# A change to a kernel

A Trainium2 kernel in raw Bass. Each change is traced through the code before it is run; then its result is given, and at the end why.

## The inputs

From the reference program:

~~~python
kernel_name = 'mk_hybrid_d2_jaxref_r8_0ae5a7'
~~~

The reference program's inputs, by name, type and shape:

~~~text
L0_attn_a_x: float32 [1, 2048, 128]
L0_attn_a_W_in: float32 [512, 128]
L0_attn_a_conv_w: float32 [256, 1, 4]
L0_attn_a_conv_b: float32 [256]
L0_attn_a_W_B: float32 [64, 256]
L0_attn_a_W_C: float32 [256, 64]
L0_attn_a_D_param: float32 [256]
L0_attn_a_W_out: float32 [128, 256]
L0_attn_a_ln_gamma: float32 [128]
L0_attn_a_ln_beta: float32 [128]
L0_attn_b_Wq: float32 [128, 128]
L0_attn_b_bq: float32 [128]
L0_attn_b_Wk: float32 [128, 128]
L0_attn_b_bk: float32 [128]
L0_attn_b_Wv: float32 [128, 128]
L0_attn_b_bv: float32 [128]
L0_attn_b_Wo: float32 [128, 128]
L0_attn_b_bo: float32 [128]
L0_attn_b_W1: float32 [128, 512]
L0_attn_b_b1: float32 [512]
L0_attn_b_W2: float32 [512, 128]
L0_attn_b_b2: float32 [128]
L0_attn_b_ln1_w: float32 [128]
L0_attn_b_ln1_b: float32 [128]
L0_attn_b_ln2_w: float32 [128]
L0_attn_b_ln2_b: float32 [128]
L0_ffn_Wr: float32 [128, 9]
L0_ffn_Wg: float32 [9, 128, 352]
L0_ffn_Wu: float32 [9, 128, 352]
L0_ffn_Wd: float32 [9, 352, 128]
L1_attn_a_Wq: float32 [128, 128]
L1_attn_a_Wk: float32 [128, 128]
L1_attn_a_Wv: float32 [128, 128]
L1_attn_a_Wo: float32 [128, 128]
L1_attn_b_bind_key: float32 [128]
L1_attn_b_unbind_key: float32 [128]
L1_attn_b_gate: float32 [1]
L1_attn_b_decay: float32 []
L1_ffn_norm1_w: float32 [128]
L1_ffn_norm2_w: float32 [128]
L1_ffn_wq: float32 [128, 128]
L1_ffn_wk: float32 [128, 128]
L1_ffn_wv: float32 [128, 128]
L1_ffn_wo: float32 [128, 128]
L1_ffn_router_w: float32 [128, 8]
L1_ffn_sh_gate: float32 [128, 256]
L1_ffn_sh_up: float32 [128, 256]
L1_ffn_sh_down: float32 [256, 128]
L1_ffn_e_gate: float32 [8, 128, 256]
L1_ffn_e_up: float32 [8, 128, 256]
L1_ffn_e_down: float32 [8, 256, 128]
~~~

## The kernel

This version passes the check below. Parts that the changes do not touch are left out, as marked.

~~~python
import concourse.bass as bass
from concourse import mybir
# ... lines 3 to 8 stand in the diff
AX = mybir.AxisListType
P = 128
N_TOK = 2048
D = 128
TILES = N_TOK // P
CHUNK = 512
CHUNKS = N_TOK // CHUNK
TPC = CHUNK // P
HEADS = 16
HD = D // HEADS
# ... lines 19 to 21 left out
D_FF = 512
# ... lines 23 to 25 left out
PARTS = 3
STACK = PARTS * PARTS * HD
SHIFT_AT = 96
UNIT = 1024
P_UNITS = 8
OUT_ROWS = 32
class Count:
    def __init__(self, sem):
        self.sem = sem
        self.at = 0
    def after(self, n):
        return self.sem, self.at + n
    def passed(self, n):
        self.at = self.at + n
class Core:
    def __init__(self, nc, ctx):
# ... lines 42 to 49 stand in the diff
        return self.counts[name]
class Chain:
    def __init__(self, engine, steps):
        self.engine = engine
        self.steps = steps
        self.n = 0
        self.offset = 0
    def mark(self, ins):
        ins.then_inc(self.steps.sem, 1)
        self.n += 1
    def link(self, ins):
        self.mark(ins)
        self.engine.wait_ge(*self.steps.after(self.offset + self.n))
def bank(c, n, width=CHUNK):
    return c.ps[:, n * CHUNK:n * CHUNK + width]
# ... lines 65 to 71 stand in the diff
    with nc.Block() as block:
        @block.gpsimd
        def _(pool):
# ... lines 75 to 92 left out
            for n, back in enumerate((128, 63)):
# ... lines 94 to 99 left out
                        keep(m, 2 * P, -P, 0, 1, MASKED)
                m = c.mask_k[:, n, :]
# ... lines 102 to 118 stand in the diff
                sp.dma_start(dst, src).then_inc(loaded.sem, 16)
                n_loaded[0] += 1
            load(c.x[:], c.i["L0_attn_a_x"].rearrange("b (t p) d -> p (b t) d", p=P))
            for name, dst in c.columns.items():
# ... lines 123 to 135 left out
            for n, name in enumerate(c.proj_names):
                load(c.proj[:, n, :], c.i[name])
            for s, name in enumerate(("bind", "unbind")):
                key = c.i[f"L1_attn_b_{name}_key"].rearrange("(o n) -> o n", o=1)
                for half in range(2):
# ... lines 141 to 147 stand in the diff
    eps = RMS_EPS if rms else LN_EPS
    chain_s = c.count("dve_chain")
# ... lines 150 to 154 left out
    links = [0]
    with nc.Block() as block:
        @block.vector
        def _(dve):
            chain = Chain(dve, chain_s)
# ... lines 160 to 164 left out
            if rms:
                chain.link(ins)
                chain.link(nc.vector.tensor_tensor(c.mean2[:], c.mv[:, :, 0], c.mv[:, :, 0], ALU.mult))
                ins = nc.vector.tensor_tensor(c.mv[:, :, 1], c.mv[:, :, 1], c.mean2[:], ALU.add)
# ... lines 169 to 179 left out
        def _(pool):
            pool.wait_ge(*stats_ready.after(1))
            pool.tensor_scalar(c.rstd[:], c.mv[:, :, 1], eps, None, ALU.add).then_inc(rstd_ready.sem, 1)
            pool.wait_ge(*rstd_ready.after(1))
            pool.tensor_tensor(c.rstd[:], c.rstd[:], c.minus_half[:], ALU.pow).then_inc(rstd_ready.sem, 1)
        if transpose:
            @block.tensor
            def _(pe):
                for t in range(TILES):
                    pe.wait_ge(*tile_ready.after(t + 1))
                    out = bank(c, t // TPC)[:, (t % TPC) * P:(t % TPC + 1) * P]
                    ins = nc.tensor.transpose(out, dst[:, t, :], c.ident[:])
                    if t % TPC == TPC - 1:
                        ins.then_inc(bank_ready.sem, 1)
            @block.scalar
            def _(act):
# ... lines 196 to 210 left out
def state_space_stage(c):
# ... lines 212 to 214 left out
    gate_taken = c.count("ss_gate_taken")
# ... lines 216 to 222 left out
    out_ready = c.count("ss_out_ready")
    added = c.count("ss_added")
    chain_s = c.count("dve_chain")
# ... lines 226 to 228 left out
    links = [0]
    with nc.Block() as block:
# ... lines 231 to 277 left out
        def _(dve):
            chain = Chain(dve, chain_s)
            chain.link(nc.vector.memset(c.decay[:], 0.95))
            for b in range(blocks):
# ... lines 282 to 284 left out
                for back in range(1, TAPS):
                    tail = c.conv[:, b, back:N_TOK]
                    ins = nc.vector.scalar_tensor_tensor(tail, xin[:, b, 0:N_TOK - back], c.conv_w[:, b, PAD - back:TAPS - back],
# ... lines 288 to 319 left out
def add_stage(c, dst, *terms, row=None, scale_row=None):
    nc = c.nc
    chain_s = c.count("dve_chain")
    links = [0]
    def along(r):
        return r.rearrange("p (o d) -> p o d", o=1).broadcast_to((P, TILES, D))
    with nc.Block() as block:
        @block.vector
        def _(dve):
            chain = Chain(dve, chain_s)
            for term in terms:
                if scale_row is not None:
                    chain.link(nc.vector.tensor_tensor(term[:], term[:], along(scale_row), ALU.mult))
                chain.link(nc.vector.tensor_tensor(dst[:], dst[:], term[:], ALU.add))
            if row is not None:
                chain.link(nc.vector.tensor_tensor(dst[:], dst[:], along(row), ALU.add))
            links[0] = chain.n
    chain_s.passed(links[0])
def hologram_stage(c):
# ... lines 339 to 347 left out
    out_ready = c.count("holo_out_ready")
    added = c.count("holo_added")
    with nc.Block() as block:
        @block.sync
        def _(sp):
            sp.dma_start(c.keys_dram, c.keys_twice[0:2, :]).then_inc(written.sem, 16)
            sp.wait_ge(*written.after(16))
            for s in range(2):
                src = bass.AP(c.keys_dram.tensor, s * 2 * D, [[1, D], [1, D]])
                sp.dma_start(c.circ[:, s, :], src).then_inc(circ_loaded.sem, 16)
        @block.scalar
        def _(act):
            nc.scalar.activation(c.decay[:], c.rows["L1_attn_b_decay"], ACT.Sigmoid).then_inc(decay_ready.sem, 1)
        @block.tensor
        def _(pe):
# ... lines 363 to 370 left out
            for t in range(TILES):
                ins = nc.tensor.matmul(bank(c, 4 + t // TPC)[:, (t % TPC) * P:(t % TPC + 1) * P],
                                       c.big[:, 0, t * P:(t + 1) * P], c.circ_a[:], start=True, stop=True)
                if t % TPC == TPC - 1:
                    ins.then_inc(out_ready.sem, 1)
        @block.vector
        def _(dve):
# ... lines 378 to 382 left out
            nc.vector.tensor_scalar(c.circ_a[:], bank(c, 2, P), c.rows["L1_attn_b_gate"], None, ALU.mult).then_inc(map_taken.sem, 1)
            dve.wait_ge(*decay_ready.after(1))
            nc.vector.tensor_tensor_scan(c.big[:, 0, :], c.decay[:, 0:1].broadcast_to((P, N_TOK)), c.ht[:], 0.0,
                                         ALU.mult, ALU.add).then_inc(scan_ready.sem, 1)
            for k in range(CHUNKS):
                dve.wait_ge(*out_ready.after(k + 1))
                tiles = c.h[:, k * TPC:(k + 1) * TPC, :]
                nc.vector.tensor_tensor(tiles, tiles, bank(c, 4 + k).rearrange("p (t d) -> p t d", d=D), ALU.add).then_inc(added.sem, 1)
# ... lines 391 to 393 left out
def project_stage(c, w, bq=None, bk=None, bv=None):
# ... lines 395 to 399 left out
    v_taken = c.count("proj_v_taken")
# ... lines 401 to 406 stand in the diff
        def _(pe):
            for n in range(2):
                for k in range(CHUNKS):
                    nc.tensor.matmul(bank(c, n * CHUNKS + k), c.proj[:, w + n, :], c.ht[:, k * CHUNK:(k + 1) * CHUNK],
                                     start=True, stop=True).then_inc(qk_ready.sem, 1)
            for t in range(TILES):
                if t % TPC == 0:
                    pe.wait_ge(*q_taken.after(2 * (t // TPC + 1)))
# ... lines 415 to 419 left out
        def _(act):
            for n, (b, taken) in enumerate(((bq, q_taken), (bk, k_taken))):
                for k in range(CHUNKS):
                    cols = slice(k * CHUNK, (k + 1) * CHUNK)
                    act.wait_ge(*qk_ready.after(n * CHUNKS + k + 1))
                    for out in (c.big[:, n, cols], c.parts[:, n, 0, cols]):
                        nc.scalar.activation(out, bank(c, n * CHUNKS + k), ACT.Identity,
                                             bias=b if b is not None else 0.0).then_inc(taken.sem, 1)
            for k in range(CHUNKS):
                act.wait_ge(*v_ready.after(k + 1))
                nc.scalar.activation(c.v[:, k * TPC:(k + 1) * TPC, :].rearrange("p t d -> p (t d)"), bank(c, k),
                                     ACT.Copy).then_inc(v_taken.sem, 1)
        @block.vector
        def _(dve):
            for n, (taken, split_done) in enumerate(((q_taken, q_split), (k_taken, k_split))):
                for k in range(CHUNKS):
                    cols = slice(k * CHUNK, (k + 1) * CHUNK)
                    x, part = c.big[:, n, cols], c.parts[:, n, :, cols]
                    dve.wait_ge(*taken.after(2 * (k + 1)))
                    nc.vector.tensor_tensor(x, x, part[:, 0, :], ALU.subtract).then_inc(split_done.sem, 1)
                    dve.wait_ge(*split_done.after(SPLIT_STEPS * k + 1))
                    nc.vector.tensor_copy(part[:, 1, :], x).then_inc(split_done.sem, 1)
                    dve.wait_ge(*split_done.after(SPLIT_STEPS * k + 2))
                    nc.vector.tensor_tensor(part[:, 2, :], x, part[:, 1, :], ALU.subtract).then_inc(split_done.sem, 1)
            if bv is not None:
# ... lines 445 to 450 stand in the diff
                for k in range(CHUNKS):
                    cols = slice(k * CHUNK, (k + 1) * CHUNK)
                    sp.wait_ge(*ready.after(SPLIT_STEPS * (k + 1)))
                    sp.dma_start(c.parts_dram[n, :, :, cols].rearrange("s p n -> p s n"), c.parts[:, n, :, cols])\
                        .then_inc(stored.sem, 16)
            sp.wait_ge(*stored.after(2 * CHUNKS * 16))
# ... lines 457 to 460 left out
    v_taken.passed(CHUNKS)
# ... lines 462 to 467 stand in the diff
    stack_copied = [c.count(f"head_stack_copied_{p}") for p in range(2)]
# ... lines 469 to 482 left out
    EXP_UNITS = TILES * N_TOK // UNIT if full else TILES * 2 * P // UNIT
    PV_STEPS = TILES if full else 1
    LOADS = 2 * PARTS
    COPIES = 2
    SMALL = 5
    def step_tensor(pe, p, i, with_max, with_exp):
        s = 2 * i + p
        def max_unit(w):
# ... lines 491 to 499 left out
            else:
                for j in range(2):
                    t = 2 * w + j
                    half = out[:, j * 2 * P:(j + 1) * 2 * P]
# ... lines 504 to 510 left out
        def exp_unit(u):
# ... lines 512 to 518 left out
            at = 2 * (u % 2)
            if full:
                kb, half = u // 2, u % 2
# ... lines 522 to 533 left out
        def pv_step(kb):
            v = c.v_head[:, 1 - p]
            for g in range(4):
                out = c.ps[OUT_ROWS * g:OUT_ROWS * (g + 1), 6 * CHUNK:7 * CHUNK]
                unit = c.prob[:, (2 * kb + g // 2) % P_UNITS, (g % 2) * CHUNK:(g % 2 + 1) * CHUNK]
# ... lines 539 to 677 left out
        cols = slice(s * HD, (s + 1) * HD) if type(s) is int else bass.ds(s * HD, HD)
# ... lines 679 to 683 left out
        rows = slice(s * HD, (s + 1) * HD) if type(s) is int else bass.ds(s * HD, HD)
# ... lines 685 to 700 left out
        dst = c.out_dram[s - 1] if type(s) is int else c.out_dram[bass.ds(s - 1, 1)].rearrange("o p n -> (o p) n")
# ... lines 702 to 704 left out
        def _(pe):
            step_tensor(pe, 0, 0, True, False)
            step_tensor(pe, 1, 0, True, True)
            with pe.Fori(1, HEADS // 2) as i:
                step_tensor(pe, 0, i, True, True)
                step_tensor(pe, 1, i, True, True)
            step_tensor(pe, 0, HEADS // 2, False, True)
        @block.scalar
        def _(act):
            step_scalar(act, 0, 0, True, False)
            step_scalar(act, 1, 0, True, True)
            with act.Fori(1, HEADS // 2) as i:
                step_scalar(act, 0, i, True, True)
                step_scalar(act, 1, i, True, True)
            step_scalar(act, 0, HEADS // 2, False, True)
        @block.vector
        def _(dve):
            step_vector(dve, 0, 0, True, False)
            step_vector(dve, 1, 0, True, True)
            with dve.Fori(1, HEADS // 2) as i:
                step_vector(dve, 0, i, True, True)
                step_vector(dve, 1, i, True, True)
            step_vector(dve, 0, HEADS // 2, False, True)
# ... lines 728 to 761 left out
def output_stage(c, w, dst):
# ... lines 763 to 766 left out
    out_ready = c.count("out_ready")
    added = c.count("out_added")
    with nc.Block() as block:
        @block.sync
        def _(sp):
            for k in range(CHUNKS):
                for n in range(2):
                    at = OUT_ROWS * k + n * HD
                    sp.dma_start(c.big[:, n, k * CHUNK:(k + 1) * CHUNK], c.out_dram[:, at:at + HD, :])\
                        .then_inc(fetched.sem, 16)
        @block.vector
        def _(dve):
# ... lines 779 to 789 left out
        def _(pe):
            for t in range(TILES):
                if t % TPC == 0:
                    pe.wait_ge(*ctx_ready.after(t // TPC + 1))
                ins = nc.tensor.matmul(bank(c, t // TPC)[:, (t % TPC) * P:(t % TPC + 1) * P], c.big[:, 0, t * P:(t + 1) * P],
                                       c.proj[:, w + 3, :], start=True, stop=True)
                if t % TPC == TPC - 1:
                    ins.then_inc(out_ready.sem, 1)
# ... lines 798 to 802 left out
def feed_forward_stage(c, dst):
# ... lines 804 to 806 left out
    out_ready = c.count("ff_out_ready")
    added = c.count("ff_added")
    blocks = D_FF // P
    with nc.Block() as block:
        @block.tensor
        def _(pe):
            def down(k):
# ... lines 814 to 820 left out
                ins.then_inc(out_ready.sem, 1)
# ... lines 822 to 832 left out
        def _(act):
            for n in range(CHUNKS * blocks):
                k, b = n // blocks, n % blocks
                act.wait_ge(*up_ready.after(n + 1))
                if k >= 2:
                    act.wait_ge(*out_ready.after(k - 1))
                nc.scalar.activation(c.hid[:, k % 2, b, :], bank(c, n % 4), ACT.Gelu_apprx_tanh,
                                     bias=c.columns["L0_attn_b_b1"][:, b:b + 1]).then_inc(act_ready.sem, 1)
        @block.vector
        def _(dve):
            for k in range(CHUNKS):
                dve.wait_ge(*out_ready.after(k + 1))
                tiles = dst[:, k * TPC:(k + 1) * TPC, :]
                nc.vector.tensor_tensor(tiles, tiles, bank(c, 4 + k % 2).rearrange("p (t d) -> p t d", d=D), ALU.add)\
                    .then_inc(added.sem, 1)
    up_ready.passed(CHUNKS * blocks)
# ... lines 849 to 1029 stand in the diff
                expert_tensor(pe, 0, i)
                expert_tensor(pe, 1, i)
# ... lines 1032 to 1037 stand in the diff
                expert_scalar(act, 2 * i)
                expert_scalar(act, 2 * i + 1)
# ... lines 1040 to 1069 stand in the diff
    with nc.Block() as block:
        @block.sync
        def _(sp):
            sp.dma_start(out.rearrange("b (t p) d -> p (b t) d", p=P), c.x[:]).then_inc(stored.sem, 16)
            sp.wait_ge(*stored.after(16))
    stored.passed(16)
PROJ = [f"L0_attn_b_W{x}" for x in "qkvo"] + [f"L1_attn_a_W{x}_T" for x in "qkvo"] + [f"L1_ffn_w{x}" for x in "qkvo"]
def hybrid_stack(nc, i, out, layers="abcdefgh"):
    with ExitStack() as ctx:
        c = Core(nc, ctx)
        c.i = i
        c.x = c.sbuf("x", [P, TILES, D])
# ... lines 1082 to 1102 stand in the diff
        c.ident = c.sbuf("ident", [P, P])
        c.ident16 = c.sbuf("ident16", [P, P], bf16)
# ... lines 1105 to 1114 left out
        c.ids_wide = lambda e: c.expert_ids[:, 0:e].rearrange("p (o e) -> p o e", o=1).broadcast_to((P, TILES, e))
        c.logits = c.sbuf("logits", [P, TILES, 16])
        c.probs = c.sbuf("probs", [P, TILES, 16])
        c.pick = c.sbuf("pick", [P, TILES, 16])
        c.top = c.sbuf("top", [P, TILES, 8])
        c.top_i = c.sbuf("top_i", [P, TILES, 8], u32)
        c.top_f = c.sbuf("top_f", [P, TILES, 2])
        c.top_gap = c.sbuf("top_gap", [P, TILES])
        c.total = c.sbuf("total", [P, TILES])
# ... lines 1124 to 1134 stand in the diff
        c.w_c = c.sbuf("w_c", [STATE, INNER])
        c.w_out = c.sbuf("w_out", [P, 2, D])
        c.w1 = c.sbuf("w1", [P, D_FF])
        c.w2 = c.sbuf("w2", [P, D_FF // P, D])
        c.router0 = c.sbuf("router0", [P, 9])
        c.router1 = c.sbuf("router1", [P, 8])
# ... lines 1141 to 1150 left out
        c.rows = {name: c.sbuf("row_" + name, [P, n])[:] for name, n in (
            ("L0_attn_a_ln_gamma", D), ("L0_attn_a_ln_beta", D), ("L0_attn_b_bv", D), ("L0_attn_b_bo", D),
            ("L0_attn_b_b2", D), ("L1_attn_b_decay", 1), ("L1_attn_b_gate", 1))}
        c.ps = ctx.enter_context(nc.psum_tensor("ps", [P, 8 * CHUNK], fp32))
        c.parts_dram = nc.dram_tensor("parts_dram", (2, 3, D, N_TOK), bf16).ap()
# ... lines 1156 to 1194 stand in the diff
            norm_stage(c, c.x, c.h, transpose=True)
            attention(4, window=1, dst=c.x)
# ... lines 1197 to 1205 stand in the diff
TRANSPOSED = ("L0_attn_a_W_in", "L0_attn_a_W_B", "L0_attn_a_W_C", "L0_attn_a_W_out",
# ... lines 1207 to 1225 left out
~~~

## The check

Each version is built for the chip and then run in the instruction-level simulator with its race detector on. The run must end, and the outputs must be finite and agree with the reference within bounds. A version can fail by a data race, a semaphore race, a deadlock, NaN or inf, wrong values, a read of memory that it has not written, or a refusal by the build. The simulator fills memory that was never written with NaN and refuses most reads of bytes that still belong to an earlier tile.

## Change 1, to the kernel above

~~~diff
--- before.py
+++ after.py
@@ -3,6 +3,7 @@
 from contextlib import ExitStack
 fp32 = mybir.dt.float32
 bf16 = mybir.dt.bfloat16
+fp32r = mybir.dt.float32r
 u32 = mybir.dt.uint32
 ALU = mybir.AluOpType
 ACT = mybir.ActivationFunctionType
@@ -42,8 +43,15 @@
         self.nc = nc
         self.ctx = ctx
         self.counts = {}
+        self.layers = 0
     def sbuf(self, name, shape, dt=fp32):
         return self.ctx.enter_context(self.nc.sbuf_tensor(name, shape, dt))
+    def layer(self, buffers):
+        held = ExitStack()
+        self.layers = self.layers + 1
+        made = {name: held.enter_context(self.nc.sbuf_tensor(f"{name}_{self.layers}", shape, dt))
+                for name, shape, dt in buffers}
+        return held, made
     def count(self, name):
         if name not in self.counts:
             self.counts[name] = Count(self.ctx.enter_context(self.nc.semaphore(name)))
@@ -65,7 +73,6 @@
 def constants_stage(c):
     nc = c.nc
     built = c.count("const_built")
-    zeroed = c.count("const_zeroed")
     loaded = c.count("const_loaded")
     n_loaded = [0]
     n_pool = [0]
@@ -102,17 +109,6 @@
                 step(pool.memset(m, 0.0))
                 keep(m, 2 * P, 0, -1, 1, MASKED)
                 keep(m, 2 * P, back, 1, -1, MASKED)
-        @block.vector
-        def _(dve):
-            nc.vector.memset(c.q_max[:], 0.0).then_inc(zeroed.sem, 1)
-            nc.vector.memset(c.q_exp[:], 0.0).then_inc(zeroed.sem, 1)
-            nc.vector.memset(c.k_max[:], 0.0).then_inc(zeroed.sem, 1)
-            nc.vector.memset(c.k_exp[:], 0.0).then_inc(zeroed.sem, 1)
-            dve.wait_ge(*zeroed.after(4))
-            nc.vector.memset(c.k_exp[SHIFT_AT:P], 1.0).then_inc(zeroed.sem, 1)
-            nc.vector.memset(c.v_head[:], 0.0).then_inc(zeroed.sem, 1)
-            dve.wait_ge(*zeroed.after(6))
-            nc.vector.memset(c.v_head[:, :, :, HD:2 * HD], 1.0).then_inc(zeroed.sem, 1)
         @block.sync
         def _(sp):
             def load(dst, src):
@@ -141,7 +137,6 @@
                     load(c.keys_twice[s:s + 1, half * D:(half + 1) * D], key)
             sp.wait_ge(*loaded.after(16 * n_loaded[0]))
     built.passed(n_pool[0])
-    zeroed.passed(7)
     loaded.passed(16 * n_loaded[0])
 def norm_stage(c, src, dst, rms=False, transpose=False, scale=None, shift=None, add=None):
     nc = c.nc
@@ -401,6 +396,7 @@
     q_split = c.count("proj_q_split")
     k_split = c.count("proj_k_split")
     stored = c.count("proj_parts_stored")
+    zeroed = c.count("proj_rows_zeroed")
     SPLIT_STEPS = 3
     with nc.Block() as block:
         @block.tensor
@@ -445,6 +441,14 @@
                 dve.wait_ge(*v_taken.after(CHUNKS))
                 nc.vector.tensor_tensor(c.v[:], c.v[:], bv.rearrange("p (o d) -> p o d", o=1).broadcast_to((P, TILES, D)),
                                         ALU.add)
+        @block.gpsimd
+        def _(pool):
+            for n, (rows, value) in enumerate(((c.q_max[64:P], 0.0), (c.q_exp[64:P], 0.0), (c.k_max[64:P], 0.0),
+                                               (c.k_exp[64:SHIFT_AT], 0.0), (c.k_exp[SHIFT_AT:P], 1.0),
+                                               (c.v_head[:], 0.0), (c.v_head[:, :, :, HD:2 * HD], 1.0))):
+                if n:
+                    pool.wait_ge(*zeroed.after(n))
+                pool.memset(rows, value).then_inc(zeroed.sem, 1)
         @block.sync
         def _(sp):
             for n, ready in enumerate((q_split, k_split)):
@@ -462,6 +466,7 @@
     q_split.passed(CHUNKS * SPLIT_STEPS)
     k_split.passed(CHUNKS * SPLIT_STEPS)
     stored.passed(2 * CHUNKS * 16)
+    zeroed.passed(7)
 def heads_stage(c, window=None):
     nc = c.nc
     stack_loaded = [c.count(f"head_stack_loaded_{p}") for p in range(2)]
@@ -849,181 +854,218 @@
     act_ready.passed(CHUNKS * blocks)
     out_ready.passed(CHUNKS)
     added.passed(CHUNKS)
-def router_stage(c, router, experts, soft_of_probs):
-    nc = c.nc
-    logits_ready = c.count("router_logits_ready")
-    chain_s = c.count("dve_chain")
-    shifted_ready = c.count("router_shifted_ready")
-    exp_ready = c.count("router_exp_ready")
-    links = [0]
-    E = experts
-    with nc.Block() as block:
-        @block.tensor
-        def _(pe):
-            for t in range(TILES):
-                ins = nc.tensor.matmul(bank(c, 0)[:, t * 16:t * 16 + E], c.ht[:, t * P:(t + 1) * P], router[:, 0:E],
-                                       start=True, stop=True)
-            ins.then_inc(logits_ready.sem, 1)
-        @block.scalar
-        def _(act):
-            act.wait_ge(*shifted_ready.after(1))
-            nc.scalar.activation(c.probs[:, :, 0:E], c.logits[:, :, 0:E], ACT.Exp).then_inc(exp_ready.sem, 1)
-            act.wait_ge(*shifted_ready.after(2))
-            nc.scalar.activation(c.top_gap[:], c.top_gap[:], ACT.Exp).then_inc(exp_ready.sem, 1)
-        @block.vector
-        def _(dve):
-            chain = Chain(dve, chain_s)
-            v = nc.vector
-            logits = c.logits[:, :, 0:E]
-            def wide(a):
-                return a.broadcast_to((P, TILES, E))
-            dve.wait_ge(*logits_ready.after(1))
-            chain.link(v.tensor_copy(logits, bank(c, 0, TILES * 16).rearrange("p (t e) -> p t e", e=16)[:, :, 0:E]))
-            for t in range(TILES):
-                ins = v.max(c.top[:, t, :], c.logits[:, t, 0:E])
-            chain.link(ins)
-            for t in range(TILES):
-                ins = v.max_index(c.top_i[:, t, :], c.top[:, t, :], c.logits[:, t, 0:E])
-            chain.link(ins)
-            chain.link(v.tensor_copy(c.top_f[:], c.top_i[:, :, 0:2]))
-            v.tensor_tensor(logits, logits, wide(c.top[:, :, 0:1]), ALU.subtract).then_inc(shifted_ready.sem, 1)
-            if soft_of_probs:
-                dve.wait_ge(*exp_ready.after(1))
-                chain.link(v.reduce_sum(c.total[:], c.probs[:, :, 0:E], AX.X))
-                chain.link(v.reciprocal(c.total[:], c.total[:]))
-                for_second = c.second[:]
-                chain.link(v.tensor_tensor(c.pick[:, :, 0:E], c.ids_wide(E), wide(c.top_f[:, :, 1:2]), ALU.is_equal))
-                chain.link(v.tensor_tensor(c.pick[:, :, 0:E], c.pick[:, :, 0:E], c.probs[:, :, 0:E], ALU.mult))
-                chain.link(v.reduce_sum(for_second, c.pick[:, :, 0:E], AX.X))
-                chain.link(v.tensor_scalar(for_second, for_second, 1.0, None, ALU.subtract))
-                v.tensor_tensor(c.top_gap[:], for_second, c.total[:], ALU.mult).then_inc(shifted_ready.sem, 1)
-            else:
-                v.tensor_tensor(c.top_gap[:], c.top[:, :, 1], c.top[:, :, 0], ALU.subtract).then_inc(shifted_ready.sem, 1)
-            dve.wait_ge(*exp_ready.after(2))
-            chain.link(v.tensor_scalar(c.total[:], c.top_gap[:], 1.0, None, ALU.add))
-            chain.link(v.reciprocal(c.total[:], c.total[:]))
-            chain.link(v.tensor_tensor(c.second[:], c.top_gap[:], c.total[:], ALU.mult))
-            out = c.cw[:, 0:E, :].rearrange("p e t -> p t e")
-            for n, weight in enumerate((c.total, c.second)):
-                chain.link(v.tensor_tensor(c.pick[:, :, 0:E], c.ids_wide(E), wide(c.top_f[:, :, n:n + 1]), ALU.is_equal))
-                w3 = wide(weight[:].rearrange("p (t o) -> p t o", o=1))
-                chain.link(v.tensor_tensor(c.probs[:, :, 0:E] if n else out, c.pick[:, :, 0:E], w3, ALU.mult))
-            chain.link(v.tensor_tensor(out, out, c.probs[:, :, 0:E], ALU.add))
-            links[0] = chain.n
-    logits_ready.passed(1)
-    shifted_ready.passed(2)
-    exp_ready.passed(2)
-    chain_s.passed(links[0])
-def experts_stage(c, gate_w, up_w, down_w, inner, last=None):
+def experts_stage(c, router, soft_of_probs, gate_w, up_w, down_w, inner, shared=None):
     nc = c.nc
     weights_loaded = [c.count(f"moe_weights_loaded_{p}") for p in range(2)]
+    weights_split = c.count("moe_weights_split")
+    high_ready = c.count("moe_ht_high_ready")
+    low_ready = c.count("moe_ht_low_ready")
+    logits_ready = c.count("moe_logits_ready")
+    shifted_ready = c.count("moe_shifted_ready")
+    router_exp = c.count("moe_router_exp_ready")
+    chain_s = c.count("dve_chain")
+    cw_ready = c.count("moe_cw_ready")
     cw_staged = c.count("moe_cw_staged")
     pair_ready = c.count("moe_gate_up_ready")
-    gate_taken = c.count("moe_gate_taken")
+    silu_ready = c.count("moe_silu_ready")
     hid_ready = c.count("moe_hidden_ready")
+    hid_high = c.count("moe_hidden_high_ready")
+    hid_low = c.count("moe_hidden_low_ready")
     out_ready = c.count("moe_out_ready")
     out_added = c.count("moe_out_added")
     J = (inner + P - 1) // P
     sizes = [min(P, inner - j * P) for j in range(J)]
     whole = inner // P
     LOADS = 3 + (1 if inner % P else 0)
-    def load(sp, p, n, src=None):
+    SPLITS = 2 * LOADS
+    PAIRS = 4
+    UNITS = CHUNKS * J
+    E = router.shape[1]
+    links = [0]
+    def load(sp, p, i, src=None):
+        n = 2 * i + p
         if type(n) is not int or n > 1:
-            sp.wait_ge(*out_ready.after((n - 1) * CHUNKS))
+            sp.wait_ge(*weights_split.after((n - 1) * SPLITS))
         if src is None:
             if type(n) is int:
-                g, u, d = gate_w[n], up_w[n], down_w[n]
+                src = gate_w[n], up_w[n], down_w[n]
             else:
-                g, u, d = (a[bass.ds(n, 1)].rearrange("o a b -> (o a) b") for a in (gate_w, up_w, down_w))
-        else:
-            g, u, d = src
+                src = [w[bass.ds(n, 1)].rearrange("o a b -> (o a) b") for w in (gate_w, up_w, down_w)]
+        g, u, d = src
         sp.dma_start(c.wg[:, p, 0:inner], g).then_inc(weights_loaded[p].sem, 16)
         sp.dma_start(c.wu[:, p, 0:inner], u).then_inc(weights_loaded[p].sem, 16)
         sp.dma_start(c.wd[:, p, 0:whole, :], d[0:whole * P, :].rearrange("(j p) d -> p j d", p=P)).then_inc(weights_loaded[p].sem, 16)
         if inner % P:
             sp.dma_start(c.wd[0:inner % P, p, whole, :], d[whole * P:inner, :]).then_inc(weights_loaded[p].sem, 16)
+    def split_weights(pool, p, i):
+        n = 2 * i + p
+        pool.wait_ge(*weights_loaded[p].after((i + 1) * LOADS * 16))
+        if type(n) is not int or n > 1:
+            pool.wait_ge(*out_ready.after((n - 1) * CHUNKS))
+        pieces = [(c.wg[:, p, 0:inner], c.wg_part[:, p, :, 0:inner]), (c.wu[:, p, 0:inner], c.wu_part[:, p, :, 0:inner]),
+                  (c.wd[:, p, 0:whole, :], c.wd_part[:, p, :, 0:whole, :])]
+        if inner % P:
+            pieces.append((c.wd[0:inner % P, p, whole, :], c.wd_part[0:inner % P, p, :, whole, :]))
+        for k, (w, part) in enumerate(pieces):
+            pool.tensor_copy(part[:, 0], w).then_inc(weights_split.sem, 1)
+            pool.wait_ge(*weights_split.after(n * SPLITS + 2 * k + 1))
+            pool.tensor_tensor(part[:, 1], w, part[:, 0], ALU.subtract).then_inc(weights_split.sem, 1)
+    PASSES = ((0, 0), (0, 1), (1, 0))
     def expert_tensor(pe, p, i):
         n = 2 * i + p
-        pe.wait_ge(*weights_loaded[p].after((i + 1) * LOADS * 16))
+        pe.wait_ge(*weights_split.after((n + 1) * SPLITS))
         def up(k):
+            if type(n) is int and n == 0:
+                pe.wait_ge(*low_ready.after(k + 1))
             for j in range(J):
                 unit = k * J + j
                 b = unit % 2
                 if unit >= 2 or type(n) is not int or n > 0:
-                    pe.wait_ge(*hid_ready.after((n * CHUNKS) * J + unit - 1))
+                    pe.wait_ge(*hid_ready.after(n * UNITS + unit - 1))
                 m = sizes[j]
-                cols = slice(j * P, j * P + m)
-                nc.tensor.matmul(bank(c, b)[0:m], c.wg[:, p, cols], c.ht[:, k * CHUNK:(k + 1) * CHUNK], start=True, stop=True)
-                nc.tensor.matmul(bank(c, 2 + b)[0:m], c.wu[:, p, cols], c.ht[:, k * CHUNK:(k + 1) * CHUNK],
-                                 start=True, stop=True).then_inc(pair_ready.sem, 1)
+                for w, at in ((c.wg_part, b), (c.wu_part, 2 + b)):
+                    for a, (u, v) in enumerate(PASSES):
+                        ins = nc.tensor.matmul(bank(c, at)[0:m], w[:, p, u, j * P:j * P + m],
+                                               c.ht_part[:, v, k * CHUNK:(k + 1) * CHUNK], start=(a == 0), stop=(a == 2))
+                ins.then_inc(pair_ready.sem, 1)
         def down(k):
-            pe.wait_ge(*hid_ready.after((n * CHUNKS + k + 1) * J))
+            pe.wait_ge(*hid_low.after(n * UNITS + (k + 1) * J))
             if k >= 2 or type(n) is not int or n > 0:
                 pe.wait_ge(*out_added.after(n * CHUNKS + k - 1))
             for t in range(TPC):
                 for j in range(J):
                     m = sizes[j]
-                    ins = nc.tensor.matmul(bank(c, 4 + k % 2)[:, t * P:(t + 1) * P], c.hid[0:m, k % 2, j, t * P:(t + 1) * P],
-                                           c.wd[0:m, p, j, :], start=(j == 0), stop=(j == J - 1))
+                    for a, (u, v) in enumerate(PASSES):
+                        ins = nc.tensor.matmul(bank(c, 4 + k % 2)[:, t * P:(t + 1) * P], c.hid_part[0:m, u, k % 2, j, t * P:(t + 1) * P],
+                                               c.wd_part[0:m, p, v, j, :], start=(j == 0 and a == 0), stop=(j == J - 1 and a == 2))
             ins.then_inc(out_ready.sem, 1)
-            return ins
         for k in range(CHUNKS):
             up(k)
             if k:
                 down(k - 1)
         down(CHUNKS - 1)
+    def hidden(unit):
+        return sizes[unit % J], (unit // J) % 2, unit % J
+    def high(act, n, unit):
+        m, half, j = hidden(unit)
+        act.wait_ge(*hid_ready.after(n * UNITS + unit + 1))
+        if j == 0 and (unit >= 2 * J or type(n) is not int or n > 0):
+            act.wait_ge(*out_ready.after(n * CHUNKS + unit // J - 1))
+        nc.scalar.activation(c.hid_part[0:m, 0, half, j, :], c.hid[0:m, half, j, :], ACT.Copy).then_inc(hid_high.sem, 1)
     def expert_scalar(act, n):
+        for unit in range(UNITS):
+            m = sizes[unit % J]
+            act.wait_ge(*pair_ready.after(n * UNITS + unit + 1))
+            if unit >= 2 or type(n) is not int or n > 0:
+                act.wait_ge(*hid_ready.after(n * UNITS + unit - 1))
+            nc.scalar.activation(c.silu[0:m, unit % 2, :], bank(c, unit % 2)[0:m], ACT.Silu).then_inc(silu_ready.sem, 1)
+            if unit:
+                high(act, n, unit - 1)
+            if type(n) is int and n == 0 and unit == J - 1:
+                router_scalar(act)
+        high(act, n, UNITS - 1)
+    def low(dve, n, unit):
+        m, half, j = hidden(unit)
+        dve.wait_ge(*hid_high.after(n * UNITS + unit + 1))
+        nc.vector.tensor_tensor(c.hid_part[0:m, 1, half, j, :], c.hid[0:m, half, j, :], c.hid_part[0:m, 0, half, j, :],
+                                ALU.subtract).then_inc(hid_low.sem, 1)
+    def add(dve, p, n, k, weighted):
+        dve.wait_ge(*out_ready.after(n * CHUNKS + k + 1))
+        if k == 0 and weighted:
+            dve.wait_ge(*cw_staged.after(n + 1))
+        for t in range(TPC):
+            tile = c.x[:, k * TPC + t, :]
+            out = bank(c, 4 + k % 2)[:, t * P:(t + 1) * P]
+            if weighted:
+                ins = nc.vector.scalar_tensor_tensor(tile, out, c.cw_now[:, p, k * TPC + t:k * TPC + t + 1], tile,
+                                                     ALU.mult, ALU.add)
+            else:
+                ins = nc.vector.tensor_tensor(tile, tile, out, ALU.add)
+        ins.then_inc(out_added.sem, 1)
+    def expert_vector(dve, p, i, weighted=True):
+        n = 2 * i + p
         for k in range(CHUNKS):
             for j in range(J):
                 unit = k * J + j
-                m = sizes[j]
-                act.wait_ge(*pair_ready.after(n * CHUNKS * J + unit + 1))
-                if unit >= 2 or type(n) is not int or n > 0:
-                    act.wait_ge(*hid_ready.after(n * CHUNKS * J + unit - 1))
-                nc.scalar.activation(c.silu[0:m, unit % 2, :], bank(c, unit % 2)[0:m], ACT.Silu).then_inc(gate_taken.sem, 1)
-    def expert_vector(dve, p, n, weighted=True):
-        def add(k):
-            dve.wait_ge(*out_ready.after(n * CHUNKS + k + 1))
-            if k == 0 and weighted:
-                dve.wait_ge(*cw_staged.after(n + 1))
-            for t in range(TPC):
-                tile = c.x[:, k * TPC + t, :]
-                out = bank(c, 4 + k % 2)[:, t * P:(t + 1) * P]
-                if weighted:
-                    ins = nc.vector.scalar_tensor_tensor(tile, out, c.cw_now[:, p, k * TPC + t:k * TPC + t + 1], tile,
-                                                         ALU.mult, ALU.add)
-                else:
-                    ins = nc.vector.tensor_tensor(tile, tile, out, ALU.add)
-            ins.then_inc(out_added.sem, 1)
-        for k in range(CHUNKS):
-            for j in range(J):
-                unit = k * J + j
-                m = sizes[j]
-                dve.wait_ge(*gate_taken.after(n * CHUNKS * J + unit + 1))
-                if j == 0 and (k >= 2 or type(n) is not int or n > 0):
-                    dve.wait_ge(*out_ready.after(n * CHUNKS + k - 1))
-                nc.vector.tensor_tensor(c.hid[0:m, k % 2, j, :], c.silu[0:m, unit % 2, :], bank(c, 2 + unit % 2)[0:m],
+                m, half, _ = hidden(unit)
+                dve.wait_ge(*silu_ready.after(n * UNITS + unit + 1))
+                nc.vector.tensor_tensor(c.hid[0:m, half, j, :], c.silu[0:m, unit % 2, :], bank(c, 2 + unit % 2)[0:m],
                                         ALU.mult).then_inc(hid_ready.sem, 1)
+                if unit:
+                    low(dve, n, unit - 1)
+            if type(n) is int and n == 0 and k == 0:
+                router_vector(dve)
             if k:
-                add(k - 1)
-        add(CHUNKS - 1)
-    def expert_pool(pool, p, n):
+                add(dve, p, n, k - 1, weighted)
+            elif type(n) is not int or n > 0:
+                add(dve, 1 - p, n - 1, CHUNKS - 1, True)
+        low(dve, n, UNITS - 1)
+    def expert_pool(pool, p, i):
+        n = 2 * i + p
         if type(n) is not int or n > 1:
             pool.wait_ge(*out_added.after((n - 1) * CHUNKS))
+        if type(n) is int and n == 0:
+            pool.wait_ge(*cw_ready.after(1))
         src = c.cw[:, n, :] if type(n) is int else c.cw[:, bass.ds(n, 1), :].rearrange("p o t -> p (o t)")
         pool.tensor_copy(c.cw_now[:, p, :], src).then_inc(cw_staged.sem, 1)
-    PAIRS = 4
+    def router_scalar(act):
+        act.wait_ge(*shifted_ready.after(1))
+        nc.scalar.activation(c.probs[:, :, 0:E], c.logits[:, :, 0:E], ACT.Exp).then_inc(router_exp.sem, 1)
+        act.wait_ge(*shifted_ready.after(2))
+        nc.scalar.activation(c.top_gap[:], c.top_gap[:], ACT.Exp).then_inc(router_exp.sem, 1)
+    def router_vector(dve):
+        chain = Chain(dve, chain_s)
+        v = nc.vector
+        logits = c.logits[:, :, 0:E]
+        def wide(a):
+            return a.broadcast_to((P, TILES, E))
+        dve.wait_ge(*logits_ready.after(1))
+        chain.link(v.tensor_copy(logits, bank(c, 6, TILES * 16).rearrange("p (t e) -> p t e", e=16)[:, :, 0:E]))
+        for t in range(TILES):
+            ins = v.max(c.top[:, t, :], c.logits[:, t, 0:E])
+        chain.link(ins)
+        for t in range(TILES):
+            ins = v.max_index(c.top_i[:, t, :], c.top[:, t, :], c.logits[:, t, 0:E])
+        chain.link(ins)
+        v.tensor_tensor(logits, logits, wide(c.top[:, :, 0:1]), ALU.subtract).then_inc(shifted_ready.sem, 1)
+        chain.link(v.tensor_copy(c.top_f[:], c.top_i[:, :, 0:2]))
+        if soft_of_probs:
+            chain.link(v.tensor_tensor(c.pick[:, :, 0:E], c.ids_wide(E), wide(c.top_f[:, :, 1:2]), ALU.is_equal))
+            dve.wait_ge(*router_exp.after(1))
+            chain.link(v.reduce_sum(c.total[:], c.probs[:, :, 0:E], AX.X))
+            chain.link(v.reciprocal(c.total[:], c.total[:]))
+            chain.link(v.tensor_tensor(c.pick[:, :, 0:E], c.pick[:, :, 0:E], c.probs[:, :, 0:E], ALU.mult))
+            chain.link(v.reduce_sum(c.second[:], c.pick[:, :, 0:E], AX.X))
+            chain.link(v.tensor_scalar(c.second[:], c.second[:], 1.0, None, ALU.subtract))
+            v.tensor_tensor(c.top_gap[:], c.second[:], c.total[:], ALU.mult).then_inc(shifted_ready.sem, 1)
+        else:
+            v.tensor_tensor(c.top_gap[:], c.top[:, :, 1], c.top[:, :, 0], ALU.subtract).then_inc(shifted_ready.sem, 1)
+        dve.wait_ge(*router_exp.after(2))
+        chain.link(v.tensor_scalar(c.total[:], c.top_gap[:], 1.0, None, ALU.add))
+        chain.link(v.reciprocal(c.total[:], c.total[:]))
+        chain.link(v.tensor_tensor(c.second[:], c.top_gap[:], c.total[:], ALU.mult))
+        out = c.cw[:, 0:E, :].rearrange("p e t -> p t e")
+        for n, weight in enumerate((c.total, c.second)):
+            chain.link(v.tensor_tensor(c.pick[:, :, 0:E], c.ids_wide(E), wide(c.top_f[:, :, n:n + 1]), ALU.is_equal))
+            w3 = wide(weight[:].rearrange("p (t o) -> p t o", o=1))
+            chain.link(v.tensor_tensor(c.probs[:, :, 0:E] if n else out, c.pick[:, :, 0:E], w3, ALU.mult))
+        v.tensor_tensor(out, out, c.probs[:, :, 0:E], ALU.add).then_inc(cw_ready.sem, 1)
+        links[0] = chain.n
     with nc.Block() as block:
         @block.sync
         def _(sp):
             load(sp, 0, 0)
-            load(sp, 1, 1)
+            load(sp, 1, 0)
             with sp.Fori(1, PAIRS) as i:
-                load(sp, 0, 2 * i)
-                load(sp, 1, 2 * i + 1)
-            load(sp, 0, 2 * PAIRS, last)
+                load(sp, 0, i)
+                load(sp, 1, i)
+            load(sp, 0, PAIRS, shared)
         @block.tensor
         def _(pe):
+            for t in range(TILES):
+                ins = nc.tensor.matmul(bank(c, 6)[:, t * 16:t * 16 + E], c.ht[:, t * P:(t + 1) * P], router[:, 0:E],
+                                       start=True, stop=True)
+            ins.then_inc(logits_ready.sem, 1)
             expert_tensor(pe, 0, 0)
             expert_tensor(pe, 1, 0)
             with pe.Fori(1, PAIRS) as i:
@@ -1032,6 +1074,9 @@
             expert_tensor(pe, 0, PAIRS)
         @block.scalar
         def _(act):
+            for k in range(CHUNKS):
+                cols = slice(k * CHUNK, (k + 1) * CHUNK)
+                nc.scalar.activation(c.ht_part[:, 0, cols], c.ht[:, cols], ACT.Copy).then_inc(high_ready.sem, 1)
             expert_scalar(act, 0)
             expert_scalar(act, 1)
             with act.Fori(1, PAIRS) as i:
@@ -1040,30 +1085,41 @@
             expert_scalar(act, 2 * PAIRS)
         @block.vector
         def _(dve):
+            for k in range(CHUNKS):
+                cols = slice(k * CHUNK, (k + 1) * CHUNK)
+                dve.wait_ge(*high_ready.after(k + 1))
+                nc.vector.tensor_tensor(c.ht_part[:, 1, cols], c.ht[:, cols], c.ht_part[:, 0, cols], ALU.subtract)\
+                    .then_inc(low_ready.sem, 1)
             expert_vector(dve, 0, 0)
-            expert_vector(dve, 1, 1)
+            expert_vector(dve, 1, 0)
             with dve.Fori(1, PAIRS) as i:
-                expert_vector(dve, 0, 2 * i)
-                expert_vector(dve, 1, 2 * i + 1)
-            expert_vector(dve, 0, 2 * PAIRS, weighted=last is None)
+                expert_vector(dve, 0, i)
+                expert_vector(dve, 1, i)
+            expert_vector(dve, 0, PAIRS, weighted=shared is None)
+            add(dve, 0, 2 * PAIRS, CHUNKS - 1, shared is None)
         @block.gpsimd
         def _(pool):
+            split_weights(pool, 0, 0)
+            split_weights(pool, 1, 0)
             expert_pool(pool, 0, 0)
-            expert_pool(pool, 1, 1)
+            expert_pool(pool, 1, 0)
             with pool.Fori(1, PAIRS) as i:
-                expert_pool(pool, 0, 2 * i)
-                expert_pool(pool, 1, 2 * i + 1)
-            if last is None:
-                expert_pool(pool, 0, 2 * PAIRS)
+                split_weights(pool, 0, i)
+                expert_pool(pool, 0, i)
+                split_weights(pool, 1, i)
+                expert_pool(pool, 1, i)
+            split_weights(pool, 0, PAIRS)
+            if shared is None:
+                expert_pool(pool, 0, PAIRS)
     N = 2 * PAIRS + 1
     for p in range(2):
         weights_loaded[p].passed((PAIRS + 1 - p) * LOADS * 16)
-    cw_staged.passed(N if last is None else N - 1)
-    pair_ready.passed(N * CHUNKS * J)
-    gate_taken.passed(N * CHUNKS * J)
-    hid_ready.passed(N * CHUNKS * J)
-    out_ready.passed(N * CHUNKS)
-    out_added.passed(N * CHUNKS)
+    for s, n in ((weights_split, N * SPLITS), (high_ready, CHUNKS), (low_ready, CHUNKS), (logits_ready, 1),
+                 (shifted_ready, 2), (router_exp, 2), (chain_s, links[0]), (cw_ready, 1),
+                 (cw_staged, N if shared is None else N - 1), (pair_ready, N * UNITS), (silu_ready, N * UNITS),
+                 (hid_ready, N * UNITS), (hid_high, N * UNITS), (hid_low, N * UNITS), (out_ready, N * CHUNKS),
+                 (out_added, N * CHUNKS)):
+        s.passed(n)
 def store_stage(c, out):
     nc = c.nc
     stored = c.count("result_stored")
@@ -1082,21 +1138,7 @@
         c.h = c.sbuf("h", [P, TILES, D])
         c.n = c.sbuf("n", [P, TILES, D])
         c.ht = c.sbuf("ht", [P, N_TOK])
-        c.big = c.sbuf("big", [P, 6, N_TOK])
-        scratch = c.sbuf("scratch", [P, 6 * N_TOK], bf16)
-        c.conv = scratch[:, 0:4 * N_TOK].bitcast(fp32).rearrange("p (b n) -> p b n", b=2)
-        c.bu = c.conv[:, 0, :]
-        c.state = c.conv[:, 1, :]
         c.decay = c.sbuf("decay", [P, 1])
-        c.v = c.n
-        c.parts = scratch[:, :].rearrange("p (a s n) -> p a s n", a=2, s=3)
-        c.q_max = c.sbuf("q_max", [P, 2, N_TOK], bf16)
-        c.q_exp = c.sbuf("q_exp", [P, 2, N_TOK], bf16)
-        c.k_max = c.sbuf("k_max", [P, 2, N_TOK], bf16)
-        c.k_exp = c.sbuf("k_exp", [P, 2, N_TOK], bf16)
-        c.v_head = c.sbuf("v_head", [P, 2, TILES, OUT_ROWS])
-        c.prob = c.big[:, 2:6, :].rearrange("p a (b n) -> p (a b) n", n=UNIT)
-        c.out_head = c.sbuf("out_head", [P, 2, CHUNK])
         c.mx = c.sbuf("mx", [P, TILES, CHUNKS])
         c.rowmax = c.sbuf("rowmax", [P, TILES])
         c.shift = c.sbuf("shift", [P, PARTS, TILES], bf16)
@@ -1124,11 +1166,6 @@
         c.second = c.sbuf("second", [P, TILES])
         c.cw = c.sbuf("cw", [P, 9, TILES])
         c.cw_now = c.sbuf("cw_now", [P, 2, TILES])
-        c.wg = c.sbuf("wg", [P, 2, 352])
-        c.wu = c.sbuf("wu", [P, 2, 352])
-        c.wd = c.sbuf("wd", [P, 2, 3, D])
-        c.silu = c.sbuf("silu", [P, 2, CHUNK])
-        c.hid = c.sbuf("hid", [P, 2, 4, CHUNK])
         c.conv_w = c.sbuf("conv_w", [P, 2, TAPS])
         c.w_in = c.sbuf("w_in", [P, 2 * INNER])
         c.w_b = c.sbuf("w_b", [P, 2, STATE])
@@ -1156,39 +1193,77 @@
         c.out_dram = nc.dram_tensor("out_dram", (HEADS, P, CHUNK), fp32).ap()
         c.keys_dram = nc.dram_tensor("keys_dram", (2, 2 * D), fp32).ap()
         constants_stage(c)
+        def state_space():
+            held, m = c.layer((("big", [P, 6, N_TOK], fp32), ("conv", [P, 2, N_TOK], fp32)))
+            with held:
+                c.big, c.conv = m["big"], m["conv"]
+                c.bu, c.state = c.conv[:, 0, :], c.conv[:, 1, :]
+                norm_stage(c, c.x, c.h, transpose=True)
+                state_space_stage(c)
+                norm_stage(c, c.h, c.n)
+                add_stage(c, c.x, c.n, scale_row=c.rows["L0_attn_a_ln_gamma"], row=c.rows["L0_attn_a_ln_beta"])
+        def experts(router, soft_of_probs, weights, inner, shared=None):
+            J = (inner + P - 1) // P
+            held, m = c.layer((("ht_part", [P, 2, N_TOK], fp32r), ("wg", [P, 2, inner], fp32), ("wu", [P, 2, inner], fp32),
+                               ("wd", [P, 2, J, D], fp32), ("wg_part", [P, 2, 2, inner], fp32r),
+                               ("wu_part", [P, 2, 2, inner], fp32r), ("wd_part", [P, 2, 2, J, D], fp32r),
+                               ("silu", [P, 2, CHUNK], fp32), ("hid", [P, 2, J, CHUNK], fp32),
+                               ("hid_part", [P, 2, 2, J, CHUNK], fp32r)))
+            with held:
+                c.ht_part, c.silu, c.hid, c.hid_part = m["ht_part"], m["silu"], m["hid"], m["hid_part"]
+                c.wg, c.wu, c.wd = m["wg"], m["wu"], m["wd"]
+                c.wg_part, c.wu_part, c.wd_part = m["wg_part"], m["wu_part"], m["wd_part"]
+                experts_stage(c, router, soft_of_probs, *(i[w] for w in weights), inner,
+                              shared=[i[w] for w in shared] if shared else None)
         def experts0():
             norm_stage(c, c.x, c.h, transpose=True)
-            router_stage(c, c.router0, 9, False)
-            experts_stage(c, i["L0_ffn_Wg"], i["L0_ffn_Wu"], i["L0_ffn_Wd"], 352)
+            experts(c.router0, False, ("L0_ffn_Wg", "L0_ffn_Wu", "L0_ffn_Wd"), 352)
         def attention(w, window=None, dst=None, bq=None, bk=None, bv=None):
-            project_stage(c, w, bq, bk, bv)
-            heads_stage(c, window)
-            output_stage(c, w, dst)
+            held, m = c.layer((("qk", [P, 2, N_TOK], fp32), ("prob", [P, P_UNITS, UNIT], fp32),
+                               ("parts", [P, 2, PARTS, N_TOK], bf16), ("q_max", [P, 2, N_TOK], bf16),
+                               ("q_exp", [P, 2, N_TOK], bf16), ("k_max", [P, 2, N_TOK], bf16),
+                               ("k_exp", [P, 2, N_TOK], bf16), ("v", [P, TILES, D], fp32),
+                               ("v_head", [P, 2, TILES, OUT_ROWS], fp32), ("out_head", [P, 2, CHUNK], fp32)))
+            with held:
+                c.big, c.prob, c.parts, c.v = m["qk"], m["prob"], m["parts"], m["v"]
+                c.q_max, c.q_exp, c.k_max, c.k_exp = m["q_max"], m["q_exp"], m["k_max"], m["k_exp"]
+                c.v_head, c.out_head = m["v_head"], m["out_head"]
+                project_stage(c, w, bq, bk, bv)
+                heads_stage(c, window)
+                output_stage(c, w, dst)
         def experts1():
             norm_stage(c, c.x, c.h)
             norm_stage(c, c.h, c.n, rms=True, transpose=True, scale=c.columns["L1_ffn_norm1_w"])
             attention(8, dst=c.h)
             norm_stage(c, c.h, c.n, rms=True, transpose=True, scale=c.columns["L1_ffn_norm2_w"])
             add_stage(c, c.x, c.h)
-            router_stage(c, c.router1, 8, True)
-            experts_stage(c, i["L1_ffn_e_gate"], i["L1_ffn_e_up"], i["L1_ffn_e_down"], 256,
-                          last=(i["L1_ffn_sh_gate"], i["L1_ffn_sh_up"], i["L1_ffn_sh_down"]))
-        if "a" in layers:
-            norm_stage(c, c.x, c.h, transpose=True)
-            state_space_stage(c)
-            norm_stage(c, c.h, c.n)
-            add_stage(c, c.x, c.n, scale_row=c.rows["L0_attn_a_ln_gamma"], row=c.rows["L0_attn_a_ln_beta"])
-        if "b" in layers:
-            experts0()
-        if "c" in layers:
+            experts(c.router1, True, ("L1_ffn_e_gate", "L1_ffn_e_up", "L1_ffn_e_down"), 256,
+                    shared=("L1_ffn_sh_gate", "L1_ffn_sh_up", "L1_ffn_sh_down"))
+        def local_attention():
             norm_stage(c, c.x, c.h)
             norm_stage(c, c.h, c.n, transpose=True, scale=c.columns["L0_attn_b_ln1_w"], shift=c.columns["L0_attn_b_ln1_b"])
             attention(0, window=0, dst=c.h, bq=c.columns["L0_attn_b_bq"], bk=c.columns["L0_attn_b_bk"],
                       bv=c.rows["L0_attn_b_bv"])
             add_stage(c, c.h, row=c.rows["L0_attn_b_bo"])
             norm_stage(c, c.h, c.n, transpose=True, scale=c.columns["L0_attn_b_ln2_w"], shift=c.columns["L0_attn_b_ln2_b"])
-            feed_forward_stage(c, c.h)
+            held, m = c.layer((("ff_hid", [P, 2, D_FF // P, CHUNK], fp32),))
+            with held:
+                c.hid = m["ff_hid"]
+                feed_forward_stage(c, c.h)
             add_stage(c, c.x, c.h, row=c.rows["L0_attn_b_b2"])
+        def hologram():
+            norm_stage(c, c.x, c.h, transpose=True)
+            held, m = c.layer((("scan", [P, 1, N_TOK], fp32),))
+            with held:
+                c.big = m["scan"]
+                hologram_stage(c)
+            add_stage(c, c.x, c.h)
+        if "a" in layers:
+            state_space()
+        if "b" in layers:
+            experts0()
+        if "c" in layers:
+            local_attention()
         if "d" in layers:
             experts0()
         if "e" in layers:
@@ -1197,9 +1272,7 @@
         if "f" in layers:
             experts1()
         if "g" in layers:
-            norm_stage(c, c.x, c.h, transpose=True)
-            hologram_stage(c)
-            add_stage(c, c.x, c.h)
+            hologram()
         if "h" in layers:
             experts1()
         store_stage(c, out)
~~~

### Trace

1. The hunks, in order.
   - `fp32r` is named, and `Core` gains `layers` and `layer()`, an ExitStack of SBUF tensors.
   - `constants_stage` loses the `vector` block and `zeroed`; the 7 memsets move to `project_stage` on gpsimd, with `proj_rows_zeroed`, mostly over rows 64 to 127.
   - `router_stage` is merged into `experts_stage`: logits go to bank 6, and gate, up and down become three fp32r matmuls each. The new semaphores include `weights_split`, `high_ready`, `low_ready`, `silu_ready`, `hid_high`, `hid_low` and `cw_ready`.
   - `big`, `scratch`, `q_max`, `v_head`, `wg`, `hid` and others become per-layer buffers, and the layer functions are rewrapped.

2. Zeroing. The old code cleared whole tensors; the new code clears `q_max[64:P]`, `q_exp[64:P]`, `k_max[64:P]` and `k_exp[64:SHIFT_AT]` and sets `k_exp[SHIFT_AT:P]` to 1.0. Does anything read rows 0 to 63 before they are written? `STACK = PARTS * PARTS * HD` is 3·3·8 = 72, so the stack spans rows 0 to 71, and the cleared region starts below its end. `LOADS = 2 * PARTS` gives six loads a step, consistent with 24 rows each for q and k. The loads themselves are left out. Rows 72 to 127 are covered for both slots. `v_head` is cleared whole and then its 1.0 columns are set; `pool.wait_ge(*zeroed.after(n))` orders that pair. GpSimd writes only SBUF here, and the starts 64 and 96 are quadrant starts.

3. Space. Removed in KiB: 48 + 24 + 32 + 4 + 4 + 2.75 + 2.75 + 3 + 4 + 16 = 140.5. Attention holds 16 + 32 + 24 + 32 + 8 + 4 + 4 = 120. Experts at 352 hold 16 + 5.5 + 3 + 11 + 6 + 4 + 12 + 24 = 81.5, state space 64, feed-forward 16, scan 8. `with held:` frees each before the next, so the peak falls.

4. Could a reused address still be in use by the previous layer? The layers are separated by whole Blocks. The printed DMAs are waited for in their stage: `parts` by `sp.wait_ge(*stored.after(2 * CHUNKS * 16))`, weights by the pool's `weights_loaded` wait. `out_head` stores sit in left-out lines. Views hold: `c.big[:, n, ...]` uses n < 2 in projection and output, `c.big[:, 0, :]` in the hologram, `prob` keeps [P, 8, 1024], and feed-forward's `c.hid` has 4 blocks.

5. Weight slots, J = 3, LOADS = 4, SPLITS = 8. Load n = 2 waits `weights_split` 8, which is expert 0's slot fully read. Split n = 2 waits `weights_loaded[0]` at 128 and `out_ready` 4, so expert 0's matmuls are done with `wg_part[0]`. Inside, k = 1 waits n·8 + 3, covering its high copy before the subtract. At n = 8, i = 4: loads reach 5·64 on slot 0 and 4·64 on slot 1, matching `(PAIRS + 1 - p) * LOADS * 16`. PE waits (n + 1)·8.

6. First trip of expert 0. Act: silu0, silu1, high0, silu2, high1, router_scalar. DVE: hid0, hid1, low0, hid2, low1, router_vector. Does act block on `shifted_ready` before DVE can reach it? low1 needs high1, which precedes router_scalar, and logits come first on PE, so it closes. With J = 2 act does silu0, silu1, high0, router_scalar and DVE needs only low0.

7. Pool then holds in `expert_pool(0, 0)` at `cw_ready`. Both first splits precede that, so PE is fed. DVE's add of chunk 0 waits `cw_staged` 1, after router_vector has already signalled `cw_ready`. No cycle.

8. down(0) waits `hid_low` 3. low2 is issued at unit 3 after hid3, which needs silu3 and hence up(1); PE issues up(1) before down(0). high2 follows silu3 on act. At the end low11 and high11 come after the loops, and down(3) waits `hid_low` 12: satisfied.

9. Middle trip, n = 3. high at unit 0 waits `out_ready` 11, down(2) of expert 2; at unit 3 it waits 12. down(0) waits `out_added` 11, down(1) waits 12, whose add is issued by DVE at the end of k = 0. `expert_pool` n = 3 waits `out_added` 8, reached in expert 2's k = 0, and that needs only split 2. None waits on something behind itself.

10. Does DVE overwrite `c.hid` early, since its old `out_ready` wait before the product went? hid6 follows add(0), which waits `out_ready` 1; PE reached that only after `hid_low` 3, so high and low of units 0 to 2 are done. Across experts, k = 0 follows add(2) of the previous one and k = 1 follows add(3), so the removed wait is implied.

11. `hid_part` high at unit 6 waits `out_ready` 1 and low waits `hid_high` 7, so down(0) has finished with half 0. `silu` slots and banks 0 to 3 are guarded by `hid_ready` unit − 1 on act and PE. Banks 4 and 5 by `out_added`. Bank 6 serves only logits, read after `logits_ready`.

12. Accumulation: the Trainium skill's PSUM page says a `first_mm` matmul clears bits over the bank, not the data. In down each 128-column group finishes all J·3 passes before the next starts; up uses one group per bank. Groups do not interleave.

13. Router chain: `top_f` reads `top_i` after a link; `probs` is read after `router_exp` 1 and rewritten after 2. `cw` readers wait `cw_ready`. `cw_now[p]` is rewritten after adds of n − 2.

14. Operands: both matmul sides are fp32r, outputs are fp32 PSUM with 512 or 128 columns, and every part is written under an fp32r name by act, DVE or GpSimd. Rows stop at m = 96 on both sides of the third block, so unwritten rows are not read. high·high, high·low and low·high leave out only low·low, while the router still uses plain fp32. The Trainium skill does not say how fp32r rounds; the split recovers what the high part loses.

15. x updates: add (n + 1, k) waits `out_ready`, whose matmul waited `out_added` through (n + 1, k − 2), which includes (n, k). Final counts: 9·UNITS highs and lows, 9·4 adds with the trailing `add`.

16. No fault is met in the printed lines. The riskiest new access is the `c.hid` overwrite without its own wait, closed by `dve.wait_ge(*out_ready.after(n * CHUNKS + k + 1))` in the preceding `add`. Residual risk lies in fp32r rules and the left-out head loads. The forecast is that the version should pass.

Verdict before the run: it passes the check (chance of passing: 80 in 100).

### Result

The version passed the check.

## Why change 1 passed

A near version deadlocked:

~~~text
DeadlockException: Deadlock detected!
simulate(): machine quiescent with 18 timeline(s) still parked — deadlock:
  core 0 I-1016: parked on SemWait { wait: SyncWait { sync_type: semaphore, id: 134, ant_name: Some("moe_hidden_low_ready"), wait_mode: sem_ge_imm, wait_value: Some(12), wait_reg: None }, receive_overhead_ns: 12 }
  core 0 I-21200: parked on SemWait { wait: SyncWait { sync_type: semaphore, id: 122, ant_name: Some("moe_weights_split"), wait_mode: sem_ge_reg, wait_value: None, wait_reg: Some("SP_tmp_759") }, receive_overhead_ns: 0 }
[cut]
~~~

From that version to this one (the hunks that bear on the fault; 2 others are left out):

~~~diff
--- before.py
+++ after.py
@@ -961,10 +960,11 @@
                 act.wait_ge(*hid_ready.after(n * UNITS + unit - 1))
             nc.scalar.activation(c.silu[0:m, unit % 2, :], bank(c, unit % 2)[0:m], ACT.Silu).then_inc(silu_ready.sem, 1)
-            if unit or type(n) is not int or n > 0:
+            if unit:
                 high(act, n, unit - 1)
             if type(n) is int and n == 0 and unit == J - 1:
                 router_scalar(act)
+        high(act, n, UNITS - 1)
     def low(dve, n, unit):
-        m, half, j = hidden(unit % UNITS)
+        m, half, j = hidden(unit)
         dve.wait_ge(*hid_high.after(n * UNITS + unit + 1))
         nc.vector.tensor_tensor(c.hid_part[0:m, 1, half, j, :], c.hid[0:m, half, j, :], c.hid_part[0:m, 0, half, j, :],
@@ -992,5 +992,5 @@
                 nc.vector.tensor_tensor(c.hid[0:m, half, j, :], c.silu[0:m, unit % 2, :], bank(c, 2 + unit % 2)[0:m],
                                         ALU.mult).then_inc(hid_ready.sem, 1)
-                if unit or type(n) is not int or n > 0:
+                if unit:
                     low(dve, n, unit - 1)
             if type(n) is int and n == 0 and k == 0:
@@ -1000,4 +1000,5 @@
             elif type(n) is not int or n > 0:
                 add(dve, 1 - p, n - 1, CHUNKS - 1, True)
+        low(dve, n, UNITS - 1)
     def expert_pool(pool, p, i):
         n = 2 * i + p
@@ -1083,5 +1084,4 @@
                 expert_scalar(act, 2 * i + 1)
             expert_scalar(act, 2 * PAIRS)
-            high(act, 2 * PAIRS, UNITS - 1)
         @block.vector
         def _(dve):
@@ -1097,5 +1097,4 @@
                 expert_vector(dve, 1, i)
             expert_vector(dve, 0, PAIRS, weighted=shared is None)
-            low(dve, 2 * PAIRS, UNITS - 1)
             add(dve, 0, 2 * PAIRS, CHUNKS - 1, shared is None)
         @block.gpsimd
~~~

Each expert's PE program ends with `down(CHUNKS - 1)`, whose first wait is `hid_low.after(n * UNITS + (k + 1) * J)`. For expert 0 at 352 wide, J = 3 and UNITS = 12, so it needs 12 low parts. `low` and `high` run one unit late, so the twelfth must be issued outside the unit loop. The trailing `high(act, n, UNITS - 1)` and `low(dve, n, UNITS - 1)` do that.

The near version deferred both into the next expert, under `if unit or type(n) is not int or n > 0:`. There the last `high` came after the next expert's first Silu, which waits on `pair_ready`. The matmuls behind that wait sit on PE after `down(3)`, so PE, ScalarE and VectorE formed a cycle. I-1016 is parked on `moe_hidden_low_ready` at 12, which is likely expert 0's `down(3)`. I-21200, waiting on `moe_weights_split` through an SP register, is likely a later weight load starved downstream.

The deciding rule comes from the code: a wait must not need an increment that is issued behind it. Chunks inside an expert are safe because `up(k)` precedes `down(k - 1)`, so unit 3 can carry the low part of unit 2.

On a chip. No chip run of this version is shown, and a pass in the simulator leaves that open.

The trace in hindsight. The forecast was right. Step 8 decided it: "low11 and high11 come after the loops, and down(3) waits `hid_low` 12: satisfied" names the exact wait on which the near version parks. The run settles step 14's doubt about fp32r operands and precision within the check's bounds. Step 2's head loads and step 4's `out_head` stores rested on left-out lines, and the pass shows no fault there.

To carry over. When a software-pipelined stage lags by one unit, check that the consumer's last wait in each outer trip does not need a lagged item issued only in the next trip, behind work that the consumer itself must start.
